# A change to a kernel

A Trainium2 kernel in raw Bass. Each change is traced through the code before it is run; then its result is given, and at the end why.

## The inputs

The reference program's inputs, by name, type and shape:

~~~text
L0_attn_a_x: float32 [4, 2048, 256]
L0_attn_a_Wq: float32 [256, 256]
L0_attn_a_bq: float32 [256]
L0_attn_a_Wk: float32 [256, 256]
L0_attn_a_bk: float32 [256]
L0_attn_a_Wv: float32 [256, 256]
L0_attn_a_bv: float32 [256]
L0_attn_a_Wo: float32 [256, 256]
L0_attn_a_bo: float32 [256]
L0_attn_b_W_KQV: float32 [768, 256]
L0_attn_b_W_O: float32 [256, 256]
L0_ffn_scores: float32 [1024, 8]
L0_ffn_expert_weights: float32 [1024, 2]
L0_ffn_expert_indices: int32 [1024, 2]
L0_ffn_w1: float32 [8, 256, 1024]
L0_ffn_w2: float32 [8, 1024, 256]
L0_ffn_bias: float32 [256]
~~~

## The kernel

This version passes the check below. Parts that the changes do not touch are left out, as marked.

~~~python
from contextlib import ExitStack
import numpy as np
import concourse.bass as bass
from concourse import mybir
F32 = mybir.dt.float32
BF16 = mybir.dt.bfloat16
I32 = mybir.dt.int32
ALU = mybir.AluOpType
ACT = mybir.ActivationFunctionType
AX_X = mybir.AxisListType.X
P = 128
B, L, D = 4, 2048, 256
H, DH = 16, 16
KD = D // P
TT = L // P
QW = 512
NQ = L // QW
E, FF, TOPK = 8, 1024, 2
# ... lines 19 to 24 stand in the diff
LOWEST = -3.0e38
SLOTS = 4
GROUP = 4
NPART = 6
Q_PARTS = (0, 0, 0, 1, 1, 2)
K_PARTS = (0, 1, 2, 0, 1, 0)
POS = 12
# ... lines 32 to 38 stand in the diff
HI_UNITS = sum(1 for qb, _, _ in UNIT if qb >= TT // 2)
LO, HI = -1, -2
LO_STEP, HI_STEP = 5, 32
FIRST_LO = next(n for n, x in enumerate(BLOCK) if x[0] == 1)
# ... lines 43 to 45 left out
FIRST_HI = 36
FIRST_STREAM = list(range(FIRST_HI)) + [HI] + list(range(FIRST_HI, UNITS))
ITEMS = UNITS + 2
MBANKS = 3
# ... lines 50 to 59 left out
def projections():
    seq = [("q", u) for u in range(2 * NQ)] + [("v", t) for t in range(TT // 2)]
    rest = [x for i in range(TT // 2) for x in (("v", TT // 2 + i), ("q", 2 * NQ + i))]
    done = 0
    for i, x in enumerate(rest):
        seq.append(x)
        while done < len(FIRST_STREAM) * (i + 1) // len(rest):
            seq.append(("m", done))
            done += 1
# ... lines 69 to 78 stand in the diff
        def sem(name):
            return ctx.enter_context(nc.semaphore(name))
        xb = sb("xb", [P, TT, D])
        xn = sb("xn", [P, TT, D])
        xT_f = sb("xT", [P, KD * L])
        parts_f = sb("parts", [P, 12 * L // 2])
        stack_f = sb("stacks", [P, 2 * SLOTS * L // 2])
        v_all = sb("v_all", [P, TT, D])
        v_head = sb("v_head", [P, 2, TT, 2 * DH])
        probs = sb("probs", [P, 8, QW])
# ... lines 89 to 92 left out
        cosb = sb("cosb", [P, L])
        sinb = sb("sinb", [P, L])
        fb_bc = sb("fb_bc", [P, D])
        bqk = sb("bqk", [P, 2, KD])
        identf = sb("identf", [P, P])
# ... lines 98 to 107 left out
        r1 = sb("r1", [P, TT])
        rstd = sb("rstd", [P, TT])
        part_max = sb("part_max", [P, TT, NQ])
        negmax = sb("negmax", [P, TT])
        cres = sb("cres", [P, 2, TT // 2])
        cpart = sb("cpart", [P, 2, 3, TT // 2], BF16)
        crow = sb("crow", [3 * TT // 2, 2, P], BF16)
# ... lines 115 to 135 stand in the diff
            return stacks[:, 2 * s, :]
        def k_stack(s):
            return stacks[:, 2 * s + 1, :]
        ps_s = ctx.enter_context(nc.psum_tensor("ps_s", [P, 3, QW], F32))
        ps_m = ctx.enter_context(nc.psum_tensor("ps_m", [P, MBANKS, QW], F32))
        ps_acc = ctx.enter_context(nc.psum_tensor("ps_acc", [P, QW], F32))
        ps_o = ctx.enter_context(nc.psum_tensor("ps_o", [P, QW], F32))
# ... lines 143 to 150 stand in the diff
        consts_in = sem("consts_in")
        weights_in = sem("weights_in")
        xb_in = sem("xb_in")
        xn_in = sem("xn_in")
        x_stored = sem("x_stored")
# ... lines 156 to 159 left out
        dve_step = sem("dve_step")
        pool_step = sem("pool_step")
# ... lines 162 to 164 left out
        xn_ready = sem("xn_ready")
        xn_turned = sem("xn_turned")
        xT_ready = sem("xT_ready")
        v_mm = sem("v_mm")
        v_ready = sem("v_ready")
        qk_mm = sem("qk_mm")
        rotated = sem("rotated")
        roped = sem("roped")
        part1_out = sem("part1_out")
        res_out = sem("res_out")
        part2_out = sem("part2_out")
        qk_split = sem("qk_split")
# ... lines 177 to 184 left out
        acc_out = sem("acc_out")
        sum_mm = sem("sum_mm")
# ... lines 187 to 189 left out
        o_norm = sem("o_norm")
        stack_free = sem("stack_free")
        ot_mm = sem("ot_mm")
        ot_out = sem("ot_out")
        y_mm = sem("y_mm")
        y_added = sem("y_added")
# ... lines 196 to 207 stand in the diff
        def upto(per, ly, b16, n, more=0):
            return b16 * per + (per * (ly * B * H + n) + more)
        def item_count(ly, hb, h, at):
            if h is None:
# ... lines 212 to 218 stand in the diff
            return ((res_out, rotated)[ly] if kind == "q" else v_ready,
                    b16 + (i + 1 if ly and kind == "q" else ly * B * TT + i + 1))
        block = ctx.enter_context(nc.Block())
        @block.sync
# ... lines 223 to 229 stand in the diff
            def weights(ly):
                w, w_o = ((w_a, wo_a), (w_b, wo_b))[ly]
                n = w.shape[1]
                sp.dma_start(wqkv[:, :, 0:n], w.rearrange("(k p) n -> p k n", p=P)).then_inc(weights_in, 16)
                sp.dma_start(wo[:, :, :], w_o.rearrange("(k p) n -> p k n", p=P)).then_inc(weights_in, 16)
                for s in range(SLOTS):
                    sp.dma_start(k_stack(s)[c_row[ly]:c_row[ly] + 3, :], ones_rows).then_inc(ones_in, 16)
            def load_stack(ly, b16, h):
                s = h % SLOTS
                half, r = h // 8, 16 * (h % 8)
                sp.wait_ge(stack_free, upto(1, ly, b16, h, 1))
                sp.sem_inc(passed, 1)
                if h % 8 == 0:
                    sp.wait_ge(qk_split, upto(1, ly, b16, 8 * half + 8))
                for stack, source, proj in ((q_stack(s), Q_PARTS, 0), (k_stack(s), K_PARTS, 1)):
                    for g, i in enumerate(source):
                        to = prod_row[ly] + 16 * g
                        sp.dma_start(stack[to:to + 16, :], part(proj, half, i)[r:r + 16, :]).then_inc(stack_in[s], 16)
                if ly == 0:
                    sp.dma_start(q_stack(s)[0:POS, :], q_pos[h]).then_inc(stack_in[s], 16)
                    sp.dma_start(k_stack(s)[0:POS, :], k_pos[h]).then_inc(stack_in[s], 16)
            def load_rows(ly, b16, h, g):
                s = h % SLOTS
                first = (TT // 2 * P, 0)[g]
                if g:
                    before = item_count(ly, b16, h, LO_STEP + 1 if h + 1 < H else 0)
                elif h == 0:
                    before = item_count(ly, b16, None, FIRST_HI)
                else:
                    before = item_count(ly, b16, h - 1, HI_STEP + 2)
                sp.wait_ge(item_used, before + 1)
                for i in range(3):
                    row = q_stack(s)[c_row[ly] + i:c_row[ly] + i + 1, first:first + TT // 2 * P]
                    sp.dma_start(row, crow[TT // 2 * i:TT // 2 * (i + 1), g, :]).then_inc(rows_in[g][s], 16)
# ... lines 264 to 274 stand in the diff
                x_from = (x_in, x_a)[ly]
                for h in range(3):
                    load_stack(ly, b16, h)
                load_rows(ly, b16, 0, 0)
                load_rows(ly, b16, 0, 1)
                sp.wait_ge(x_stored, b * 32 + (ly * stored + 1))
                sp.sem_inc(passed, 1)
                sp.dma_start(xb[:, :, :], rows_of(x_from, b)).then_inc(xb_in, 16)
                sp.wait_ge(xn_turned, turned(ly, b16, TT))
                sp.sem_inc(passed, 1)
                if last:
                    sp.dma_start(xn[:, 0:NFT, :], rows_of(x_raw, ROUTED, NFT)).then_inc(xn_in, 16)
                else:
                    sp.dma_start(xn[:, :, :], rows_of(x_from, b + 1)).then_inc(xn_in, 16)
                for h in range(H):
                    if h + 3 < H:
                        load_stack(ly, b16, h + 3)
                    if h + 1 < H:
                        load_rows(ly, b16, h + 1, 0)
# ... lines 294 to 299 stand in the diff
                sp.sem_inc(passed, 1)
                sp.dma_start(rows_of(x_raw, b, NFT), xb[:, 0:NFT, :]).then_inc(x_stored, 16)
                sp.wait_ge(x_staged, upto(1, ly, b16, TT))
                sp.sem_inc(passed, 1)
                sp.dma_start(rows_of((x_a, out)[ly], b), staged).then_inc(x_stored, 16)
            for ly in range(2):
                weights(ly)
                if ly == 0:
                    sp.dma_start(xn[:, :, :], rows_of(x_in, 0)).then_inc(xn_in, 16)
# ... lines 309 to 324 stand in the diff
                sp.wait_ge(x_stored, (ly + 1) * stored + 1)
        @block.gpsimd
# ... lines 327 to 334 stand in the diff
                pool.tensor_copy(v_head[:, slot, :, 0:DH], v_all[:, :, bass.ds(DH * h, DH)])\
                    .then_inc(v_head_ready, 1)
            def split_max(ly, hb, h, g):
                cols = (slice(TT // 2, TT), slice(0, TT // 2))[g]
                pool.wait_ge(m_ready, upto(2, ly, hb, h, g + 1))
                pool.sem_inc(passed, 1)
                pool.tensor_copy(cpart[:, g, 0, :], negmax[:, cols]).then_inc(pool_step, 1)
                pool.wait_ge(pool_step, upto(2 * per_group, ly, hb, h, steps + g * per_group + 1))
                pool.tensor_tensor(cres[:, g, :], negmax[:, cols], cpart[:, g, 0, :], ALU.subtract)\
                    .then_inc(pool_step, 1)
                pool.wait_ge(pool_step, upto(2 * per_group, ly, hb, h, steps + g * per_group + 2))
                pool.sem_inc(passed, 1)
                pool.tensor_copy(cpart[:, g, 1, :], cres[:, g, :]).then_inc(pool_step, 1)
                pool.wait_ge(pool_step, upto(2 * per_group, ly, hb, h, steps + g * per_group + 3))
                pool.tensor_tensor(cpart[:, g, 2, :], cres[:, g, :], cpart[:, g, 1, :], ALU.subtract)\
                    .then_inc(c_ready, 1)
            def head(ly, hb, h, slot, col_head):
# ... lines 352 to 394 stand in the diff
                for t in range(n):
                    act.wait_ge(xn_turned, turned(ly, b16, t + 1))
                    act.activation(xT[:, :, t * P:(t + 1) * P],
                                   ps_m[:, t % MBANKS, 0:D].rearrange("p (k n) -> p k n", k=KD), ACT.Copy)\
                        .then_inc(xT_ready, 1)
# ... lines 400 to 402 left out
            def acc_evac(ly, hb, h, qt):
                act.wait_ge(pv_mm, upto(GROUPS, ly, hb, h, {3: 4, 2: 7, 1: 9, 0: 10}[qt]))
                if qt == NQ - 1:
                    act.wait_ge(sum_mm, upto(1, ly, hb, h, 1))
                act.activation(acc_sb[:, qt, :], ps_acc[:, :], ACT.Copy).then_inc(acc_out, 1)
# ... lines 408 to 414 left out
            def head(ly, hb, h, j, more, after):
                for dh, n in steps_of(h):
                    if not dh or more:
                        exp_block(ly, hb, h + dh, (j + dh) % GROUP, n, False)
                    if not dh and n in ACC_STEP:
                        acc_evac(ly, hb, h, ACC_STEP[n])
                    if not more and not dh and n == 28:
                        std(after)
                    if dh and n == 3:
                        acc_evac(ly, hb, h, 0)
                    if dh and n == SUM_STEP + 1:
                        act.wait_ge(sum_mm, upto(1, ly, hb, h, 2))
                        act.activation(osum[:, :], ps_o[:, :], ACT.Copy).then_inc(sum_out, 1)
            def place(u, i):
                half, proj, n = u // 8, u // 4 % 2, u % 4
                return part(proj, half, i)[:, n * QW:(n + 1) * QW]
            def part1(ly, b16, u):
                half, proj = u // 8, u // 4 % 2
# ... lines 433 to 446 left out
            for ly in range(2):
# ... lines 448 to 455 left out
                with act.Fori(0, B) as b:
# ... lines 457 to 473 left out
                    act.wait_ge(qk_split, upto(1, ly, b16, TT))
                    for n in range(ROT):
                        exp_block(ly, b16, 0, 0, n, True)
                    with act.Fori(0, H // GROUP - 1) as i:
                        hb = b16 + GROUP * i
                        for j in range(GROUP):
                            head(ly, hb, j, j, True, None)
                    for j in range(GROUP):
                        h = H - GROUP + j
                        head(ly, b16, h, j, h + 1 < H, b + (ly * (B + 1) + 1))
                    for t in range(TT):
                        act.wait_ge(ot_mm, upto(1, ly, b16, t + 1))
# ... lines 486 to 508 stand in the diff
                    if t >= MBANKS:
                        pe.wait_ge(xT_ready, turned(ly, b16, t - MBANKS + 1))
                    for k in range(KD):
                        mm = pe.transpose(ps_m[:, t % MBANKS, k * P:(k + 1) * P], xn[:, t, k * P:(k + 1) * P],
                                          identf[:, :])
                    mm.then_inc(xn_turned, 1)
            def project(ly, b16, job):
                kind, i = JOBS[job]
# ... lines 517 to 519 left out
                if kind == "v":
                    to = ring(job * (1, 2)[ly])
                    for k in range(KD):
                        mm = pe.matmul(to[:, 0:D], xT[:, k, i * P:(i + 1) * P], wqkv[:, k, 2 * D:3 * D],
                                       start=(k == 0), stop=(k == KD - 1))
                    mm.then_inc(v_mm, 1)
                    return
                half, proj, n = i // 8, i // 4 % 2, i % 4
# ... lines 528 to 530 left out
                for bank, at in outs:
                    at += half * P
                    for k in range(KD):
                        mm = pe.matmul(ring(bank), wqkv[:, k, at:at + P], xT[:, k, n * QW:(n + 1) * QW],
                                       start=(k == 0), stop=(k == KD - 1))
                mm.then_inc(qk_mm, 1)
            def item(ly, hb, h, at, what, slot):
                before = item_count(ly, hb, h, at)
# ... lines 539 to 550 left out
                rows = c_row[ly]
# ... lines 552 to 620 left out
            def head(ly, hb, h, slot, more, more2):
                for dh, n in steps_of(h):
                    if not dh:
                        one_block(ly, hb, h, n, slot, more, False)
                        continue
                    if more:
                        one_block(ly, hb, h + 1, n, (slot + 1) % SLOTS, more2, False)
                    if 4 * (GROUPS - 1) + PV_LAG - BLOCKS == n:
                        times_v(ly, hb, h, GROUPS - 1, slot)
                    if n == SUM_STEP:
                        sum_up(ly, hb, h)
                    if n == TURN_STEP:
                        turn_sum(ly, hb, h)
            for ly in range(2):
# ... lines 635 to 637 left out
                with pe.Fori(0, B) as b:
# ... lines 639 to 658 left out
                    pe.wait_ge(o_norm, upto(1, ly, b16, H, 1))
                    for t in range(TT + 2):
                        if t < TT:
                            if t >= MBANKS:
                                pe.wait_ge(ot_out, upto(1, ly, b16, t - MBANKS + 1))
                            for k in range(KD):
                                mm = pe.transpose(ps_m[:, t % MBANKS, k * P:(k + 1) * P], oh[:, t, k * P:(k + 1) * P],
                                                  identf[:, :])
                            mm.then_inc(ot_mm, 1)
                        if t >= 2:
                            pe.wait_ge(ot_out, upto(1, ly, b16, t - 1))
                            if t - 2 >= 4:
                                pe.wait_ge(y_added, upto(1, ly, b16, t - 5))
                            for k in range(KD):
                                mm = pe.matmul(ring(t - 2)[:, 0:D], o_t[:, (t - 2) % 4, k * P:(k + 1) * P],
# ... lines 674 to 715 stand in the diff
                    return nth * ln_steps + (setup_steps + k)
                dve.wait_ge(xn_in, nth * 16 + 16)
                for t in range(TT):
                    mm = dve.bn_stats(stats[:, t, :], xn[:, t, :])
                mm.then_inc(dve_step, 1)
                dve.wait_ge(dve_step, base(1))
                dve.sem_inc(passed, 1)
                for t in range(TT):
                    mm = dve.bn_aggr(mv[:, t, :], stats[:, t, :])
                mm.then_inc(dve_step, 1)
                dve.wait_ge(dve_step, base(2))
                dve.tensor_scalar_add(vpe[:, :], mv[:, :, 1], EPS).then_inc(var_ready, 1)
                dve.wait_ge(sd_ready, nth + 1)
                dve.reciprocal(r0[:, :], sd[:, :]).then_inc(dve_step, 1)
                dve.wait_ge(dve_step, base(3))
                dve.tensor_tensor(r1[:, :], r0[:, :], r0[:, :], ALU.mult).then_inc(dve_step, 1)
                dve.wait_ge(dve_step, base(4))
                dve.tensor_tensor(r1[:, :], r1[:, :], vpe[:, :], ALU.mult).then_inc(dve_step, 1)
                dve.wait_ge(dve_step, base(5))
# ... lines 735 to 741 left out
            def use_item(ly, hb, h, at, what):
                before = item_count(ly, hb, h, at)
# ... lines 744 to 775 left out
            def head(ly, hb, h, more, more2, col, nth):
                if not more:
                    for n in range(ROT, BLOCKS):
                        beside(ly, hb, h, more, n)
                    norm(nth)
                for dh, n in steps_of(h):
                    if dh and more:
                        beside(ly, hb, h + 1, more2, n)
                    if not dh and more:
                        beside(ly, hb, h, more, n)
                normalise(ly, hb, h, col)
# ... lines 787 to 814 left out
            for ly in range(2):
                with dve.Fori(0, B) as b:
# ... lines 817 to 844 left out
                    dve.wait_ge(xb_in, 16 * (b + 1) + 16 * ly * (B + 1))
                    for t in range(TT + 1):
                        if t < TT:
                            dve.wait_ge(y_mm, upto(1, ly, b16, t + 1))
                            dve.tensor_tensor(xb[:, t, :], xb[:, t, :], ring(t)[:, 0:D], ALU.add)\
                                .then_inc(y_added, 1)
                        if ly == 0 and t >= 1:
# ... lines 852 to 872 stand in the diff
    from concourse.bass_utils import run_bass_kernel_spmd as run
    bf = ml_dtypes.bfloat16
    g = {k: np.asarray(v) for k, v in inputs.items()}
    x = np.roll(g["L0_attn_a_x"], ROUTED, axis=0).reshape(B * L, D)
    w_a = np.concatenate([g["L0_attn_a_Wq"].T, g["L0_attn_a_Wk"].T, g["L0_attn_a_Wv"].T], axis=1)
    kqv = g["L0_attn_b_W_KQV"]
    wk, wq, wv = kqv[0:D], kqv[D:2 * D], kqv[2 * D:]
    swap = np.arange(D) ^ 1
    w_b = np.concatenate([wq.T, wk.T, wv.T, wq[swap].T, wk[swap].T], axis=1)
    bqk = np.stack([g["L0_attn_a_bq"].reshape(KD, P).T, g["L0_attn_a_bk"].reshape(KD, P).T], axis=1)
# ... lines 883 to 886 left out
    cos_t = np.cos(freqs).astype(np.float32)[:, feat // 2].T
    sin_t = (np.sin(freqs).astype(np.float32)[:, feat // 2] * np.where(feat % 2, 1, -1)).T.astype(np.float32)
# ... lines 889 to 895 left out
    q_pos = np.zeros((H, POS, L), np.float32)
    k_pos = np.zeros((H, POS, L), np.float32)
# ... lines 898 to 903 left out
    eye = np.eye(P, dtype=np.float32)
# ... lines 905 to 912 left out
    def rows(v):
        return np.ascontiguousarray(np.broadcast_to(v[None, :], (P, D)))
    arrays = {
        "x_in": x, "w_a": w_a, "wo_a": g["L0_attn_a_Wo"].T, "bqk_a": bqk, "bv_a": rows(g["L0_attn_a_bv"]),
# ... lines 917 to 922 stand in the diff
    nc = bacc.Bacc("TRN2", target_bir_lowering=False, num_devices=1)
    aps, maps = {}, {}
    for name, a in arrays.items():
        a = np.ascontiguousarray(a)
        maps[name + "_dram"] = a
        aps[name] = nc.dram_tensor(name + "_dram", a.shape, mybir.dt.from_np(a.dtype), kind="ExternalInput").ap()
# ... lines 929 to 932 left out
    res = run(nc, [maps], core_ids=[0])
    return np.roll(res.results[0]["out_dram"].reshape(B, L, D), -ROUTED, axis=0)
~~~

## The check

Each version is built for the chip and then run in the instruction-level simulator with its race detector on. The run must end, and the outputs must be finite and agree with the reference within bounds. A version can fail by a data race, a semaphore race, a deadlock, NaN or inf, wrong values, a read of memory that it has not written, or a refusal by the build. The simulator fills memory that was never written with NaN and refuses most reads of bytes that still belong to an earlier tile. The race detector takes semaphore waits and drains, with what follows from them, as order. Queue order serves between TensorE's matmuls and transposes, except in the row-tile case below; on another engine it does not order a compute instruction's write after an earlier compute instruction's read, whatever the distance. It also counts as data races, when nothing orders them, two engines on one PSUM bank and 32-partition quadrant, reads included; two matmuls from different row tiles of one tiling mode into one bank and quadrant; and two Pool instructions in which different Q7 cores both read or both write the same 16 partitions, the cores being counted from each operand's start partition. A wait on an engine's compute instruction covers its earlier compute instructions. Most reads of SBUF or PSUM bytes last written under another tensor's name are refused, padding included.

## Change 1, to the kernel above

~~~diff
--- before.py
+++ after.py
@@ -19,6 +19,10 @@
 FT = 1024
 NFT = FT // P
 NF = FF // P
+ET = 2 * P
+ETILES = (FT * TOPK + E * (ET - 1)) // ET
+assert ETILES % 2
+J = NFT * TOPK
 ROUTED = 2
 EPS = 1e-5
 MASKED = -1e30
@@ -32,7 +36,7 @@
 UNITS = sum(4 * (qt + 1) for qt in range(NQ))
 BLOCKS = sum(4 * (qt + 1) for qt in range(NQ))
 LOADS = 2 * NPART
-CONSTS = 16 * 13
+CONSTS = 16 * 15
 BLOCK = [(qt, kb, max(0, P * (kb - 4 * qt))) for qt in reversed(range(NQ)) for kb in range(4 * qt + 4)]
 UNIT = [(qb, kc, QW if kc < qt else P * (qb - 4 * qt + 1))
         for qt in reversed(range(NQ)) for qb in range(4 * qt, 4 * qt + 4) for kc in range(qt + 1)]
@@ -69,10 +73,12 @@
     return seq
 PROJECTIONS = projections()
 JOBS = [x for x in PROJECTIONS if x[0] != "m"]
-def build(nc, x_in, w_a, wo_a, bqk_a, bv_a, bo_a, w_b, wo_b, cos_t, sin_t, q_pos, k_pos, ones_rows,
+def build(nc, x_in, w_a, wo_a, bqk_a, bv_a, bo_a, w_b, wo_b, tri_in, ramp_in, cos_t, sin_t, q_pos, k_pos, ones_rows,
           ident_in, mask_in, sel_in, e_w, e_idx, w1, w2, fbias, out):
     x_a = nc.dram_tensor("x_after_a", (B * L, D), F32, kind="Internal").ap()
     x_raw = nc.dram_tensor("x_before_ffn", (B * FT, D), F32, kind="Internal").ap()
+    xs = nc.dram_tensor("rows_by_expert", (ETILES * ET, D), F32, kind="Internal").ap()
+    ys = nc.dram_tensor("ffn_by_expert", (ETILES * ET, D), F32, kind="Internal").ap()
     with ExitStack() as ctx:
         def sb(name, shape, dt=F32):
             return ctx.enter_context(nc.sbuf_tensor(name, shape, dt))
@@ -115,21 +121,27 @@
         recip = sb("recip", [P, NQ, 4])
         ewt = sb("ewt", [P, NFT, TOPK])
         eix = sb("eix", [P, NFT, TOPK], I32)
-        eixf = sb("eixf", [P, NFT, TOPK])
-        wtok = sb("wtok", [P, E, NFT])
+        slot_of = sb("slot_of", [P, J], I32)
+        expert_of = sb("expert_of", [P, ETILES], I32)
         bv_bc, bo_bc = wqkv[:, 0, 3 * D:4 * D], wqkv[:, 0, 4 * D:5 * D]
         xT = xT_f[:, :].rearrange("p (k n) -> p k n", k=KD)
         oh = xT_f[:, :].rearrange("p (t d) -> p t d", d=D)
         parts = parts_f[:, :].bitcast(BF16).rearrange("p (a n) -> p a n", n=L)
         stacks = stack_f[:, :].bitcast(BF16).rearrange("p (a n) -> p a n", n=L)
         qf, res, rot1, rot2 = (probs[:, 2 * i:2 * i + 2, :] for i in range(4))
-        epick = probs[:, 0, 0:E * NFT * TOPK].rearrange("p (e t k) -> p e t k", e=E, t=NFT)
+        tri, all_ones = probs[:, 1, 0:P], probs[:, 1, P:2 * P]
+        choice = probs[:, 0, 0:J]
+        onehot, before, rank = (probs[:, 2 + i, 0:E * J].rearrange("p (e j) -> p e j", e=E) for i in range(3))
+        n_of, tiles_of, tiles_to, base_of = (probs[:, 5, i * E:(i + 1) * E] for i in range(4))
+        slot_f, expert_f, ramp = (probs[:, 6, i * J:i * J + n] for i, n in enumerate((J, ETILES, ETILES)))
         o_t = acc_sb[:, :, 0:D]
         staged = parts_f[:, 12 * L // 2 - TT * D:].rearrange("p (t d) -> p t d", d=D)
         w1_sb = stack_f[:, 0:2 * KD * FF].rearrange("p (s k f) -> p s k f", s=2, k=KD)
         w2_sb = stack_f[:, 2 * KD * FF:].rearrange("p (s f d) -> p s f d", s=2, f=NF)
-        hid = parts_f[:, 0:2 * NF * QW].rearrange("p (s f n) -> p s f n", s=2, f=NF)
-        facc = v_all[:, 0:NFT, :]
+        hid = parts_f[:, 0:NF * ET].rearrange("p (f n) -> p f n", f=NF)
+        xs_sb, xsT, ys_sb = (parts_f[:, NF * ET + i * 4 * D:NF * ET + (i + 1) * 4 * D]
+                             .rearrange("p (s c n) -> p s c n", s=2, c=2) for i in range(3))
+        picked = v_all
         def part(proj, half, i):
             return parts[:, (half * 2 + proj) * 3 + i, :]
         def q_stack(s):
@@ -143,8 +155,7 @@
         c_ps = [ps_m[:, i, 0:P // 2].bitcast(BF16) for i in range(MBANKS)]
         def ring(i):
             return (ps_s[:, 0, :], ps_s[:, 1, :], ps_s[:, 2, :], ps_acc[:, :])[i % 4]
-        def y_bank(t):
-            return (ps_m[:, 0, 0:D], ps_m[:, 1, 0:D], ps_m[:, 2, 0:D], ps_o[:, 0:D])[t]
+        y_bank = (ps_m[:, 2, 0:D], ps_o[:, 0:D])
         def s_bank(j, n):
             return (n + j) % 3, (1, 4, 4)[n] if j == 0 and n < 3 else 3
         passed = sem("passed")
@@ -196,12 +207,22 @@
         x_ready = sem("x_ready")
         x_staged = sem("x_staged")
         ffn_out = sem("ffn_out")
-        facc_zero = sem("facc_zero")
+        onehot_ready = sem("onehot_ready")
+        ranks_mm = sem("ranks_mm")
+        table_ready = sem("table_ready")
+        xs_zeroed = sem("xs_zeroed")
+        xs_scattered = sem("xs_scattered")
+        xs_in = [sem("xs_in0"), sem("xs_in1")]
+        xs_turned = sem("xs_turned")
+        xsT_ready = sem("xsT_ready")
+        ys_out = sem("ys_out")
+        ys_stored = sem("ys_stored")
+        picked_in = sem("picked_in")
+        mixed = sem("mixed")
         ew_in = [sem("ew_in0"), sem("ew_in1")]
         h_mm = sem("h_mm")
         gelu_out = sem("gelu_out")
         fy_mm = sem("fy_mm")
-        fy_added = sem("fy_added")
         prod_row = (POS, 0)
         c_row = (POS + 16 * NPART, 16 * NPART)
         assert H == TT == 4 * NQ
@@ -212,7 +233,7 @@
                 return upto(ITEMS, ly, hb, 0, at)
             return upto(ITEMS, ly, hb, h, len(FIRST_STREAM) + at)
         def turned(ly, b16, n):
-            return b16 + (ly * (B * TT + NFT) + n)
+            return b16 + (ly * B * TT + n)
         def item_at(more, n):
             return sum(len(x) for x in stream(more)[:n])
         def freed(ly, b16, kind, i):
@@ -223,7 +244,7 @@
         def _(sp):
             for dst, src in ((identf[:, :], ident_in[0]), (identb[:, :], ident_in[1]), (mask[:, :], mask_in[0]), (early[:, :], mask_in[1]),
                              (sel[:, :], sel_in), (bv_bc, bv_a), (bo_bc, bo_a), (fb_bc[:, :], fbias),
-                             (bqk[:, :, :], bqk_a), (cosb[:, :], cos_t), (sinb[:, :], sin_t),
+                             (bqk[:, :, :], bqk_a), (tri, tri_in), (ramp, ramp_in), (cosb[:, :], cos_t), (sinb[:, :], sin_t),
                              (ewt[:, :, :], e_w.rearrange("(t p) k -> p t k", p=P)),
                              (eix[:, :, :], e_idx.rearrange("(t p) k -> p t k", p=P))):
                 sp.dma_start(dst, src).then_inc(consts_in, 16)
@@ -264,11 +285,24 @@
             def rows_of(x, b, n=TT):
                 return x.rearrange("(b t p) d -> p b t d", p=P, t=n)[:, bass.ds(b, 1), :, :]\
                     .rearrange("p o t d -> p (o t) d")
-            def expert_weights(e, s):
+            sp.wait_ge(pool_step, 3)
+            for i in range(2):
+                rows = slice(i * (ETILES * ET // 2), (i + 1) * (ETILES * ET // 2))
+                sp.dma_start(xs[rows, :].rearrange("(p t) d -> p (t d)", p=P), xT_f[:, 0:ETILES * ET // 2 // P * D])\
+                    .then_inc(xs_zeroed, 16)
+            def expert_weights(i, s):
+                e = sp.value_load(expert_of[0:1, bass.ds(i, 1)], min_val=0, max_val=E - 1)
                 sp.dma_start(w1_sb[:, s, :, :], w1[bass.ds(e, 1), :, :]
                              .rearrange("o (k p) f -> p (o k) f", p=P)).then_inc(ew_in[s], 16)
                 sp.dma_start(w2_sb[:, s, :, :], w2[bass.ds(e, 1), :, :]
                              .rearrange("o (f p) d -> p (o f) d", p=P)).then_inc(ew_in[s], 16)
+            def slots(x, i):
+                return x.rearrange("(i c p) d -> p i c d", p=P, c=2)[:, bass.ds(i, 1), :, :]\
+                    .rearrange("p o c d -> p (o c) d")
+            def store_ys(ly, i, s):
+                sp.wait_ge(ys_out, 2 * i + (ly * 2 * ETILES + 3))
+                sp.sem_inc(passed, 1)
+                sp.dma_start(slots(ys, i), ys_sb[:, s, :, :]).then_inc(ys_stored, 16)
             stored = 32 * B + 16
             def batch(ly, b, last):
                 b16 = b * TT
@@ -294,6 +328,7 @@
                         load_rows(ly, b16, h + 1, 1)
                 if last:
                     sp.wait_ge(stack_free, upto(1, ly, b16, H, SLOTS))
+                    sp.wait_ge(table_ready, 2)
                     expert_weights(0, 0)
                     expert_weights(1, 1)
                 sp.wait_ge((x_ready, y_added)[ly], upto(1, ly, b16, TT))
@@ -309,16 +344,26 @@
                 with sp.Fori(0, B - 1) as b:
                     batch(ly, b, False)
                 batch(ly, B - 1, True)
+                for s in range(2):
+                    if s == 0:
+                        sp.wait_ge(xs_scattered, (ly + 1) * 16 * J)
+                    sp.dma_start(xs_sb[:, s, :, :], slots(xs, s)).then_inc(xs_in[s], 16)
                 sp.wait_ge(x_stored, ly * stored + 32 * B + 1)
                 sp.dma_start(xb[:, 0:NFT, :], rows_of(x_raw, ROUTED, NFT)).then_inc(xb_in, 16)
                 if ly == 0:
-                    sp.wait_ge(xn_turned, B * TT + NFT)
                     sp.dma_start(xn[:, :, :], rows_of(x_a, 0)).then_inc(xn_in, 16)
-                with sp.Fori(1, E // 2) as ep:
+                def next_tile(i, s):
+                    sp.wait_ge(fy_mm, 2 * i + (ly * 2 * ETILES - 2))
+                    sp.sem_inc(passed, 1)
+                    sp.dma_start(xs_sb[:, s, :, :], slots(xs, i)).then_inc(xs_in[s], 16)
+                    expert_weights(i, s)
+                    store_ys(ly, i - 2, s)
+                with sp.Fori(1, ETILES // 2) as ip:
                     for s in range(2):
-                        sp.wait_ge(fy_mm, ly * E * NFT + ep * 2 * NFT + (s - 1) * NFT)
-                        sp.sem_inc(passed, 1)
-                        expert_weights(2 * ep + s, s)
+                        next_tile(2 * ip + s, s)
+                next_tile(ETILES - 1, 0)
+                store_ys(ly, ETILES - 2, 1)
+                store_ys(ly, ETILES - 1, 0)
                 sp.wait_ge(ffn_out, (ly + 1) * NFT)
                 to = (x_a, out)[ly][ROUTED * L:ROUTED * L + FT, :].rearrange("(t p) d -> p t d", p=P)
                 sp.dma_start(to, xb[:, 0:NFT, :]).then_inc(x_stored, 16)
@@ -327,8 +372,9 @@
         def _(pool):
             pool.memset(v_head[:, :, :, :], 1.0).then_inc(pool_step, 1)
             pool.memset(zeros[:, :], 0.0).then_inc(pool_step, 1)
-            pool.wait_ge(pool_step, 2)
-            steps = 2
+            pool.memset(xT_f[:, :], 0.0).then_inc(pool_step, 1)
+            pool.wait_ge(pool_step, 3)
+            steps = 3
             per_group = 3
             def copy_v_head(slot, h):
                 pool.sem_inc(passed, 1)
@@ -352,43 +398,50 @@
                 split_max(ly, hb, h, 0)
                 split_max(ly, hb, h, 1)
                 copy_v_head(slot, col_head)
+            def batch(ly, b, last):
+                b16 = b * TT
+                for u in range(4 * NQ):
+                    if ly:
+                        pool.wait_ge(rotated, b16 + (u + 1))
+                        if u >= 2:
+                            pool.wait_ge(res_out, upto(1, ly, b16, u - 1))
+                        pool.tensor_tensor(qf[:, u % 2, :], rot1[:, u % 2, :], rot2[:, u % 2, :], ALU.add)\
+                            .then_inc(roped, 1)
+                    else:
+                        half, proj, n = u // 8, u // 4 % 2, u % 4
+                        p2, p3 = (part(proj, half, i)[:, n * QW:(n + 1) * QW] for i in (1, 2))
+                        pool.wait_ge(part2_out, upto(1, ly, b16, u + 1))
+                        pool.tensor_tensor(p3, res[:, u % 2, :], p2, ALU.subtract).then_inc(qk_split, 1)
+                    if u == 13:
+                        split_max(ly, b16, 0, 0)
+                pool.wait_ge(v_ready, upto(1, ly, b16, TT))
+                copy_v_head(0, 0)
+                split_max(ly, b16, 0, 1)
+                with pool.Fori(0, (H - 2) // 2) as i:
+                    hb = b16 + 2 * i
+                    for j in range(2):
+                        head(ly, hb, j + 1, (j + 1) % 2, 2 * i + j + 1)
+                head(ly, b16, H - 1, (H - 1) % 2, H - 1)
+                if last:
+                    pool.wait_ge(table_ready, 2)
+                    pool.wait_ge(xs_zeroed, 32)
+                    pool.wait_ge(xn_ready, (ly + 1) * (B + 1) * TT)
+                    for j in range(J):
+                        pool.indirect_dma_start(xs[:, :], bass.IndirectOffsetOnAxis(ap=slot_of[:, j:j + 1], axis=0),
+                                                xn[:, j // TOPK, :], None).then_inc(xs_scattered, 16)
+                for t in range(TT):
+                    pool.wait_ge((x_ready, y_added)[ly], upto(1, ly, b16, t + 1))
+                    pool.tensor_tensor(staged[:, t, :], xb[:, t, :], fb_bc[:, :], ALU.add).then_inc(x_staged, 1)
             for ly in range(2):
-                with pool.Fori(0, B) as b:
-                    b16 = b * TT
-                    for u in range(4 * NQ):
-                        if ly:
-                            pool.wait_ge(rotated, b16 + (u + 1))
-                            if u >= 2:
-                                pool.wait_ge(res_out, upto(1, ly, b16, u - 1))
-                            pool.tensor_tensor(qf[:, u % 2, :], rot1[:, u % 2, :], rot2[:, u % 2, :], ALU.add)\
-                                .then_inc(roped, 1)
-                        else:
-                            half, proj, n = u // 8, u // 4 % 2, u % 4
-                            p2, p3 = (part(proj, half, i)[:, n * QW:(n + 1) * QW] for i in (1, 2))
-                            pool.wait_ge(part2_out, upto(1, ly, b16, u + 1))
-                            pool.tensor_tensor(p3, res[:, u % 2, :], p2, ALU.subtract).then_inc(qk_split, 1)
-                        if u == 13:
-                            split_max(ly, b16, 0, 0)
-                    pool.wait_ge(v_ready, upto(1, ly, b16, TT))
-                    copy_v_head(0, 0)
-                    split_max(ly, b16, 0, 1)
-                    with pool.Fori(0, (H - 2) // 2) as i:
-                        hb = b16 + 2 * i
-                        for j in range(2):
-                            head(ly, hb, j + 1, (j + 1) % 2, 2 * i + j + 1)
-                    head(ly, b16, H - 1, (H - 1) % 2, H - 1)
-                    for t in range(TT):
-                        pool.wait_ge((x_ready, y_added)[ly], upto(1, ly, b16, t + 1))
-                        pool.tensor_tensor(staged[:, t, :], xb[:, t, :], fb_bc[:, :], ALU.add).then_inc(x_staged, 1)
-                pool.wait_ge(xb_in, 16 * (ly + 1) * (B + 1))
-                done = steps + (ly + 1) * 2 * B * H * per_group
-                for t in range(NFT):
-                    pool.wait_ge(fy_added, (ly + 1) * E * NFT + 1)
-                    pool.tensor_tensor(xb[:, t, :], xb[:, t, :], facc[:, t, :], ALU.add).then_inc(pool_step, 1)
-                for t in range(NFT):
-                    pool.wait_ge(pool_step, done + t + 1)
-                    pool.tensor_tensor(xb[:, t, :], xb[:, t, :], fb_bc[:, :], ALU.add).then_inc(ffn_out, 1)
-                steps += NFT
+                with pool.Fori(0, B - 1) as b:
+                    batch(ly, b, False)
+                batch(ly, B - 1, True)
+                pool.wait_ge(ys_stored, 32 + 16 * ETILES * (ly + 1))
+                for j in range(J):
+                    j = j % NFT * TOPK + j // NFT
+                    pool.indirect_dma_start(picked[:, j, :], None, ys[:, :],
+                                            bass.IndirectOffsetOnAxis(ap=slot_of[:, j:j + 1], axis=0))\
+                        .then_inc(picked_in, 16)
         @block.scalar
         def _(act):
             def turn_out(ly, b16, n):
@@ -486,23 +539,36 @@
                         if t >= 4:
                             act.wait_ge(y_mm, upto(1, ly, b16, t - 3))
                         act.activation(o_t[:, t % 4, :], ps_m[:, t % MBANKS, 0:D], ACT.Copy).then_inc(ot_out, 1)
-                turn_out(ly, B * TT, NFT)
                 if ly == 0:
                     std(B + 1)
-                with act.Fori(0, E // 2) as ep:
+                def turn_slots(i, s):
+                    act.wait_ge(xs_turned, i + (ly * ETILES + 1))
+                    act.activation(xsT[:, s, :, :], ps_m[:, s, :].rearrange("p (k n) -> p k n", k=KD), ACT.Copy)\
+                        .then_inc(xsT_ready, 1)
+                def hidden(i, s, more):
+                    for f in range(NF):
+                        act.wait_ge(h_mm, i * NF + (ly * ETILES * NF + f + 1))
+                        act.activation(hid[:, f, :], ring(f)[:, 0:ET], ACT.Gelu).then_inc(gelu_out, 1)
+                    if more:
+                        turn_slots(i + 1, 1 - s)
+                turn_slots(0, 0)
+                with act.Fori(0, ETILES // 2) as ip:
                     for s in range(2):
-                        for n in range(2):
-                            step = ep * 4 + (ly * E * 2 + 2 * s + n)
-                            for f in range(NF):
-                                act.wait_ge(h_mm, step * NF + f + 1)
-                                act.activation(hid[:, n, f, :], ring(f), ACT.Gelu).then_inc(gelu_out, 1)
+                        hidden(2 * ip + s, s, True)
+                hidden(ETILES - 1, 0, False)
         @block.tensor
         def _(pe):
             pe.wait_ge(consts_in, CONSTS)
             pe.wait_ge(pool_step, 2)
             pe.sem_inc(stack_free, SLOTS)
-            for done in (acc_out, sum_mm, o_norm, x_stored, fy_added):
+            for done in (acc_out, sum_mm, o_norm, x_stored, ys_out):
                 pe.sem_inc(done, 1)
+            pe.sem_inc(ys_stored, 32)
+            pe.wait_ge(onehot_ready, 3)
+            for i, w in enumerate((tri, all_ones)):
+                mm = pe.matmul(ps_o[:, i * P:(i + 1) * P], w, onehot.rearrange("p e j -> p (e j)"),
+                               start=True, stop=True)
+            mm.then_inc(ranks_mm, 1)
             def turn_xn(ly, b16, n):
                 for t in range(n):
                     pe.wait_ge(xn_ready, b16 + (ly * (B + 1) * TT + t + 1))
@@ -674,42 +740,84 @@
                                                wo[:, k, :], start=(k == 0), stop=(k == KD - 1))
                             mm.then_inc(y_mm, 1)
                     pe.wait_ge(y_added, upto(1, ly, b16, TT))
-                turn_xn(ly, B * TT, NFT)
-                pe.wait_ge(xT_ready, turned(ly, B * TT, NFT))
-                with pe.Fori(0, E // 2) as ep:
+                def turn_slots(i, s):
+                    pe.wait_ge(xs_in[s], (i - s) * 8 + (ly * 16 * ((ETILES + 1 - s) // 2) + 16))
+                    for k in range(KD):
+                        for c in range(2):
+                            mm = pe.transpose(ps_m[:, s, k * ET + c * P:k * ET + (c + 1) * P],
+                                              xs_sb[:, s, c, k * P:(k + 1) * P], identf[:, :])
+                    mm.then_inc(xs_turned, 1)
+                def expert_tile(i, s, more):
+                    pe.wait_ge(ew_in[s], (i - s) * 16 + (ly * 32 * ((ETILES + 1 - s) // 2) + 32))
+                    pe.wait_ge(xsT_ready, i + (ly * ETILES + 1))
+                    for f in range(NF):
+                        if f >= 4:
+                            pe.wait_ge(gelu_out, i * NF + (ly * ETILES * NF + f - 3))
+                        for k in range(KD):
+                            mm = pe.matmul(ring(f)[:, 0:ET], w1_sb[:, s, k, f * P:(f + 1) * P], xsT[:, s, k, :],
+                                           start=(k == 0), stop=(k == KD - 1))
+                        mm.then_inc(h_mm, 1)
+                    if more:
+                        turn_slots(i + 1, 1 - s)
+                    pe.wait_ge(ys_out, 2 * i + (ly * 2 * ETILES + 1))
+                    for c in range(2):
+                        for f in range(NF):
+                            if c == 0:
+                                pe.wait_ge(gelu_out, i * NF + (ly * ETILES * NF + f + 1))
+                            mm = pe.matmul(y_bank[c], hid[:, f, c * P:(c + 1) * P], w2_sb[:, s, f, :],
+                                           start=(f == 0), stop=(f == NF - 1))
+                        mm.then_inc(fy_mm, 1)
+                turn_slots(0, 0)
+                with pe.Fori(0, ETILES // 2) as ip:
                     for s in range(2):
-                        pe.wait_ge(ew_in[s], 32 * (ly * (E // 2) + ep + 1))
-                        for n in range(2):
-                            step = ep * 4 + (ly * E * 2 + 2 * s + n)
-                            for f in range(NF):
-                                if f >= 4:
-                                    pe.wait_ge(gelu_out, step * NF + f - 3)
-                                for k in range(KD):
-                                    mm = pe.matmul(ring(f), w1_sb[:, s, k, f * P:(f + 1) * P],
-                                                   xT[:, k, n * QW:(n + 1) * QW], start=(k == 0), stop=(k == KD - 1))
-                                mm.then_inc(h_mm, 1)
-                            pe.wait_ge(fy_added, step * 4 + 1)
-                            for t in range(4):
-                                for f in range(NF):
-                                    if t == 0:
-                                        pe.wait_ge(gelu_out, step * NF + f + 1)
-                                    mm = pe.matmul(y_bank(t), hid[:, n, f, t * P:(t + 1) * P],
-                                                   w2_sb[:, s, f, :], start=(f == 0), stop=(f == NF - 1))
-                                mm.then_inc(fy_mm, 1)
-                pe.wait_ge(fy_added, (ly + 1) * E * NFT + 1)
+                        expert_tile(2 * ip + s, s, True)
+                expert_tile(ETILES - 1, 0, False)
+                pe.wait_ge(ys_out, (ly + 1) * 2 * ETILES + 1)
         @block.vector
         def _(dve):
             dve.memset(part_max[:, :, :], LOWEST).then_inc(dve_step, 1)
             dve.wait_ge(consts_in, CONSTS)
-            dve.tensor_copy(eixf[:, :, :], eix[:, :, :]).then_inc(dve_step, 1)
-            dve.wait_ge(dve_step, 2)
+            count = 1
+            def done(ins):
+                nonlocal count
+                ins.then_inc(dve_step, 1)
+                count += 1
+                dve.wait_ge(dve_step, count)
+            done(dve.tensor_copy(choice, eix[:, :, :].rearrange("p t k -> p (t k)")))
+            dve.memset(all_ones, 1.0).then_inc(onehot_ready, 1)
+            dve.memset(before[:, :, 0], 0.0).then_inc(onehot_ready, 1)
             for e in range(E):
-                dve.scalar_tensor_tensor(out=epick[:, e, :, :], in0=eixf[:, :, :], scalar=float(e), in1=ewt[:, :, :],
-                                         op0=ALU.is_equal, op1=ALU.mult).then_inc(dve_step, 1)
-            dve.wait_ge(dve_step, 2 + E)
-            dve.tensor_tensor(wtok[:, :, :], epick[:, :, :, 0], epick[:, :, :, 1], ALU.add).then_inc(dve_step, 1)
-            dve.wait_ge(dve_step, 3 + E)
-            setup_steps = 3 + E
+                mm = dve.tensor_scalar(onehot[:, e, :], choice, float(e), 1.0, ALU.is_equal, ALU.mult)
+            mm.then_inc(onehot_ready, 1)
+            ranks = ps_o[:, 0:P].rearrange("p (e j) -> p e j", e=E)
+            totals = ps_o[:, P:2 * P].rearrange("p (e j) -> p e j", e=E)
+            dve.wait_ge(ranks_mm, 1)
+            for j in range(1, J):
+                done(dve.tensor_tensor(before[:, :, j], before[:, :, j - 1], totals[:, :, j - 1], ALU.add))
+            done(dve.tensor_tensor(n_of, before[:, :, J - 1], totals[:, :, J - 1], ALU.add))
+            done(dve.tensor_scalar(tiles_of, n_of, 0.0, 1.0, ALU.is_gt, ALU.mult))
+            for i in range(1, FT * TOPK // ET):
+                done(dve.scalar_tensor_tensor(out=tiles_of, in0=n_of, scalar=float(i * ET), in1=tiles_of,
+                                              op0=ALU.is_gt, op1=ALU.add))
+            done(dve.tensor_copy(tiles_to, tiles_of))
+            for e in range(1, E):
+                done(dve.tensor_tensor(tiles_to[:, e:e + 1], tiles_to[:, e - 1:e], tiles_of[:, e:e + 1], ALU.add))
+            done(dve.tensor_tensor(base_of, tiles_to, tiles_of, ALU.subtract))
+            done(dve.tensor_scalar(base_of, base_of, float(ET), 1.0, ALU.mult, ALU.mult))
+            done(dve.tensor_tensor(rank, ranks, before, ALU.add))
+            done(dve.tensor_tensor(rank, rank, base_of.rearrange("p (e o) -> p e o", o=1).broadcast_to([P, E, J]),
+                                   ALU.add))
+            done(dve.tensor_tensor(rank, rank, onehot, ALU.mult))
+            done(dve.tensor_reduce(slot_f, rank.rearrange("p e j -> p j e"), AX_X, ALU.add))
+            dve.tensor_copy(slot_of[:, :], slot_f).then_inc(table_ready, 1)
+            done(dve.memset(expert_f, 0.0))
+            for e in range(E):
+                done(dve.scalar_tensor_tensor(out=expert_f, in0=ramp, scalar=tiles_to[:, e:e + 1], in1=expert_f,
+                                              op0=ALU.is_ge, op1=ALU.add))
+            done(dve.tensor_scalar(expert_f, expert_f, float(E - 1), 1.0, ALU.min, ALU.mult))
+            dve.tensor_copy(expert_of[:, :], expert_f).then_inc(table_ready, 1)
+            dve.wait_ge(table_ready, 2)
+            setup_steps = count
             ln_steps = 6
             def norm(nth):
                 def base(k):
@@ -852,21 +960,28 @@
                             dve.wait_ge(y_added, upto(1, ly, b16, t))
                             dve.tensor_tensor(xb[:, t - 1, :], xb[:, t - 1, :], bo_bc, ALU.add)\
                                 .then_inc(x_ready, 1)
-                dve.memset(facc, 0.0).then_inc(facc_zero, 1)
-                dve.wait_ge(facc_zero, ly + 1)
                 if ly == 0:
                     norm(B + 1)
-                with dve.Fori(0, E // 2) as ep:
+                dve.wait_ge(xb_in, 16 * (ly + 1) * (B + 1))
+                for t in range(NFT):
+                    dve.tensor_tensor(xb[:, t, :], xb[:, t, :], fb_bc[:, :], ALU.add).then_inc(mixed, 1)
+                def ys_tile(i, s):
+                    for c in range(2):
+                        dve.wait_ge(fy_mm, 2 * i + (ly * 2 * ETILES + c + 1))
+                        if c == 0:
+                            dve.wait_ge(ys_stored, 16 * i + (ly * 16 * ETILES + 16))
+                        dve.tensor_copy(ys_sb[:, s, c, :], y_bank[c]).then_inc(ys_out, 1)
+                with dve.Fori(0, ETILES // 2) as ip:
                     for s in range(2):
-                        for n in range(2):
-                            step = ep * 4 + (ly * E * 2 + 2 * s + n)
-                            for t in range(4):
-                                tile = 4 * n + t
-                                dve.wait_ge(fy_mm, step * 4 + t + 1)
-                                dve.scalar_tensor_tensor(out=facc[:, tile, :], in0=y_bank(t),
-                                                         scalar=wtok[:, bass.ds(2 * ep + s, 1), tile],
-                                                         in1=facc[:, tile, :], op0=ALU.mult, op1=ALU.add)\
-                                    .then_inc(fy_added, 1)
+                        ys_tile(2 * ip + s, s)
+                ys_tile(ETILES - 1, 0)
+                for k in range(TOPK):
+                    for t in range(NFT):
+                        dve.wait_ge(picked_in, 16 * (ly * J + k * NFT + t + 1))
+                        dve.wait_ge(mixed, ly * TOPK * NFT + k * NFT + t + 1)
+                        dve.scalar_tensor_tensor(out=xb[:, t, :], in0=picked[:, t * TOPK + k, :],
+                                                 scalar=ewt[:, t, k:k + 1], in1=xb[:, t, :],
+                                                 op0=ALU.mult, op1=ALU.add).then_inc((mixed, ffn_out)[k], 1)
 def kernel(**inputs):
     import ml_dtypes
     import concourse.bacc as bacc
@@ -917,6 +1032,8 @@
         "bo_a": rows(g["L0_attn_a_bo"]), "w_b": w_b, "wo_b": g["L0_attn_b_W_O"].T, "cos_t": cos_t, "sin_t": sin_t,
         "q_pos": q_pos.astype(bf), "k_pos": k_pos.astype(bf), "ones_rows": np.ones((3, L), bf),
         "ident_f": eye, "ident_b": eye.astype(bf), "late_keys": mask.astype(bf), "early_queries": early.astype(bf), "sel_in": sel,
+        "tri_in": np.triu(eye * 0 + 1, 1).astype(np.float32),
+        "ramp_in": np.ascontiguousarray(np.broadcast_to(np.arange(ETILES, dtype=np.float32), (P, ETILES))),
         "e_w": g["L0_ffn_expert_weights"], "e_idx": g["L0_ffn_expert_indices"],
         "w1": g["L0_ffn_w1"], "w2": g["L0_ffn_w2"], "fbias": rows(g["L0_ffn_bias"]),
     }
~~~

### Trace

1. Hunks in order.
   - Constants ET=256, ETILES=4088//256=15, J=16; CONSTS 13 to 15.
   - New DRAM `xs`, `ys` (3840 rows each). New tiles `slot_of`, `expert_of`; views of `probs` for the routing table, of `parts_f` for `hid`, `xs_sb`, `xsT`, `ys_sb`; `picked` is `v_all`.
   - `y_bank` now ps_m bank 2 and ps_o. Twelve new semaphores; `turned` loses NFT.
   - SP: two loads more, zero stores of `xs` from `xT_f`, per-tile weights, `store_ys`.
   - Pool: a third memset, scatter, gather. ACT/PE: slot transposes and 256-wide tiles. DVE: table, `ys_tile`, mixing.

2. Counts. The const list is identf, identb, mask, early, sel, bv, bo, fb, bqk, tri, ramp, cos, sin, ewt, eix: 15, as CONSTS says. One zero store covers 1920 rows, 15 per partition, 3840 columns of the 4096 in `xT_f`. `probs` row 6 holds slot_f 0:16, expert_f 16:31 and ramp 32:47, apart from each other.

3. Is the table right? `tri` has ones for p<m, so `ps_o[:, 0:P]` is an exclusive rank inside column j, and the all-ones product is a column total. `before[:, :, j]` sums earlier columns, j=1..15, each behind `done`. Tiles are counted by n>0, 256, ..., 1792, a ceiling up to 2048. `base_of` is the exclusive tile sum times 256; `expert_of` counts ends at or below the ramp, capped at 7. Each DVE op has at most one PSUM input. The second `start=True` in ps_o clears only bits, as the Trainium skill's PSUM page states, so the ranks stay. DVE counts: `count` starts at 1 for the part_max memset and `setup_steps = count` follows. The values are sound.

4. Does `probs` get overwritten early? `dve.wait_ge(table_ready, 2)` precedes every norm, and projections need `xn_ready`; so later users come after the table.

5. Weights. Slot s: i=0 waits 32, i=2 waits 64, i=14 waits 256; layer 1 adds 32*8 for slot 0 and 32*7 for slot 1. `next_tile(2)` waits fy_mm 2, which is tile 0 finished, before its slot is rewritten. `expert_weights` reads `expert_of` after `table_ready` 2. These agree.

6. `hid` has one buffer: can ACT's Gelu of tile i+1 hit it while PE still reads tile i? ACT waits h_mm of tile i+1, issued on PE behind tile i's products; a wait on PE covers its earlier instructions. Ring banks: PE waited all eight gelu_out of the earlier tile before its second product. Closed.

7. xn reuse: the reload for layer 1 follows `sp.wait_ge(xs_scattered, (ly + 1) * 16 * J)`, 256, all 16 scatters. `picked` over `v_all`: SP waits ffn_out before `weights(1)`, and DVE's last mixing sets ffn_out; layer 1 projections need those weights (that PE wait is among the left-out lines). No fault is shown there. `mixed` gains 16 per layer; k=0, t=0 waits 1, and k=1, t=7 waits 16. Correct.

8. The zero stores: `sp.wait_ge(pool_step, 3)` then `sp.dma_start(xs[rows, :]..., xT_f[:, 0:...])` with `.then_inc(xs_zeroed, 16)`. The write side of `xT_f` is ordered by Pool's third memset. Who next writes these bytes? `xT` is a view of `xT_f`, and in batch 0 ACT runs `act.wait_ge(xn_turned, turned(ly, b16, t + 1))` then `act.activation(xT[:, :, t * P:(t + 1) * P], ...)`. For t=0 that writes columns 0:128 and 2048:2176 of every partition, which both zero stores read.

9. Does a chain lead from the stores' completion to that write? xn_turned comes from PE after xn_ready, from DVE after `xn_in`, from a DMA that SP issues after the zero stores. SP does not wait for xs_zeroed between. The only wait on it is Pool's `pool.wait_ge(xs_zeroed, 32)` in the last batch. The semaphore is new, so unchanged left-out lines cannot wait on it.

10. Could the shared SP queue close it? The Trainium skill's DMA page says that a later descriptor's completion within one queue of one engine implies earlier reads are done, yet nothing orders DMAs across the 16 engines. On the chip the xn load gives some cover per engine. The check, however, takes semaphore waits and drains as order. No semaphore joins the stores' reads to ACT's write, so this stands as an unordered read and write of `xT_f`.

11. `picked_in`: Pool issues 16 gathers with one semaphore, no wait between, and DVE waits 16, 32, ... 256. The first wait, 16, can be filled by parts of several gathers. The DMA page warns of exactly this with two DMAs on one semaphore. DVE could then read `picked[:, 0, :]` before it lands.

12. `ys_stored`: DVE for tile i waits 16i+16, starting from 32, so it needs store i-2. At i=2 that is 48. Store 1 is issued in `next_tile(3)` after ys_out 5, which tile 1 meets without store 0 finished (it needs only 32). So stores 0 and 1 may both be in flight on one semaphore. The final Pool wait 32+240 needs all 15, and is sound. `xs_in` and `ew_in` are split by slot and avoid this.

13. Weighing. The arithmetic and compute-engine handshakes hold. Three places rest on DMA queue order: `xT_f` in the first batch, `ys_stored` and `picked_in` at the layer's end. The first is met earliest and is on every schedule without a semaphore path; the others would show as semaphore races later. The forecast is a data race between the zero stores' read of `xT_f` and ACT's first write of `xT`. The doubt left is whether the detector credits order inside one DMA queue.

Verdict before the run: it fails with a data race (chance of passing: 21 in 100).

### Result

The version failed with a semaphore race.

~~~text
SemaphoreRace: DVE (I-18227) waits for semaphore $169 ys_stored >= 240, which can be met by SP (I-1153) (incremented it to 240) and also by SP (I-1156) (incremented it to 256): on hardware the wait may pass after either.
~~~

## Trying a fix

Step 12 found it: `ys_tile(14, 0)` waits for 240, meaning store 12, but store 13 (256) may overlap it. Each `store_ys` must await its predecessor's completion, which keeps one semaphore. Step 11's `picked_in` has the same slip; waiting for all gathers mends it.

~~~diff
--- before.py
+++ after.py
@@ -302,4 +302,5 @@
             def store_ys(ly, i, s):
                 sp.wait_ge(ys_out, 2 * i + (ly * 2 * ETILES + 3))
+                sp.wait_ge(ys_stored, 16 * i + (ly * 16 * ETILES + 32))
                 sp.sem_inc(passed, 1)
                 sp.dma_start(slots(ys, i), ys_sb[:, s, :, :]).then_inc(ys_stored, 16)
@@ -978,5 +979,5 @@
                 for k in range(TOPK):
                     for t in range(NFT):
-                        dve.wait_ge(picked_in, 16 * (ly * J + k * NFT + t + 1))
+                        dve.wait_ge(picked_in, 16 * J * (ly + 1))
                         dve.wait_ge(mixed, ly * TOPK * NFT + k * NFT + t + 1)
                         dve.scalar_tensor_tensor(out=xb[:, t, :], in0=picked[:, t * TOPK + k, :],
~~~

Store i now starts at 32 plus 16 per earlier store, so store 13 follows store 12's completion and 240 has one meaning. Store 0 passes on PE's 32, and no store waits for itself, so no deadlock arises. Waiting for 256 gathers' increments per layer leaves none outstanding. The zero stores' reads of `xT_f` precede the later `xn` load's writes ring by ring. A hidden fault in the routing or layer 1 remains the main risk. Chance of passing: 77 in 100.

The patched version passed the check.

The run confirms that the patched version passes the check (it was not run on a chip). The patch cures the fault with more order than needed. Its "must await its predecessor's completion" is too strong: a semaphore per slot would serve. It gives up two stores in flight, and mixing while later gathers land. The `picked_in` hunk was not tested alone.

## Why change 1 failed

An increment that a `wait_ge` did not count is safe when ordered after the wait or after the increments counted. The increment of store 13 was ordered neither after DVE's wait for 240 nor after store 12's increment. Before the change no such store existed: DVE added each product into `facc` in SBUF.

A chip can be harmed. The Trainium skill's DMA page says that a later DMA's early engine completions can fill a shared semaphore's count. DVE could then overwrite slot 0 under store 12 (not run).

The trace in hindsight. Step 12 reached the cause, at 48 instead of 240; step 13 then ranked it behind a false fault. Why the checker named 240 first, no run shows.

Steps 8 and 9 read the printed waits correctly; step 10 drew the false conclusion from them. It cited "implies earlier reads are done" and dismissed it because engines are unordered among themselves. The zero stores and the `xn` load are both 128-partition SP transfers, so by the DMA page's k rule each uses all 16 engines. Within each ring the later load's write comes after the earlier store's read, and `dve.wait_ge(xn_in, nth * 16 + 16)` needs every engine's completion. ACT's write follows from it. The patched version keeps these lines and passes; whether the checker used this path or another is not shown.

Step 11's concern is sound by the same DMA page, though the message does not reach it. In the patched version the first wait of a layer already needs all 16 gathers. Step 1 also miscounts: the diff adds thirteen semaphores, not twelve, since `xs_in` holds two; nothing later rests on that.

To carry over. When several DMAs share one semaphore, work out which increments each wait counts, and check that every other increment is ordered after that wait or after those increments. Before calling a DMA read unordered with a later write, check whether a later load on the same queue and engines is awaited at its full count.
